# A change to a kernel

A Trainium2 kernel in raw Bass. Each change is traced through the code before it is run; then its result is given, and at the end why.

## The inputs

From the reference program:

~~~python
kernel_name = 'mk_adaln_d1_jaxref_r4_6be65d'
~~~

The reference program's inputs, by name, type and shape:

~~~text
L0_attn_x: float32 [2, 2048, 256]
L0_attn_Wq: float32 [256, 256]
L0_attn_Wk: float32 [256, 256]
L0_attn_Wv: float32 [256, 256]
L0_attn_Wo: float32 [256, 256]
L0_ffn_w1s: float32 [256, 1024]
L0_ffn_w2s: float32 [256, 1024]
L0_ffn_w3s: float32 [1024, 256]
L0_ffn_W1: float32 [8, 256, 1024]
L0_ffn_W2: float32 [8, 256, 1024]
L0_ffn_W3: float32 [8, 1024, 256]
L0_ffn_Wg: float32 [256, 8]
L0_c: float32 [2, 256]
L0_wmod: float32 [256, 1536]
~~~

## The kernel

This version passes the check below. Parts that the changes do not touch are left out, as marked.

~~~python
import concourse.bass as bass
from concourse import mybir
from contextlib import ExitStack
F32 = mybir.dt.float32
F32R = mybir.dt.float32r
BF16 = mybir.dt.bfloat16
F16 = mybir.dt.float16
I32 = mybir.dt.int32
U32 = mybir.dt.uint32
ALU = mybir.AluOpType
ACT = mybir.ActivationFunctionType
AX = mybir.AxisListType
ds = bass.ds
P = 128
B, S, D = 2, 2048, 256
T = B * S
KD = D // P
H, HD = 16, 16
F = 1024
KF = F // P
E = 8
CHUNKS = T // P
TILE = 256
SUB = TILE // P
STEPS = T // TILE
TILES_MAX = T // TILE + E
SORTED = (TILES_MAX + 1) * TILE
XROW = D + 2
EPS = 1e-5
MASKED = -1e30
RING = 3
QK_LOADS = 8
VROW = 50
VCOLS = 3 * HD + 1
PAIRS = H // 2
QUADS = H // 4
LOOPED = ((3, 15), (19, 28))
class OwnOrder:
    def __init__(self, eng, sem, passed=0):
        self.eng, self.sem, self.passed, self.n = eng, sem, passed, 0
    def __call__(self, ins):
        ins.then_inc(self.sem, 1)
        self.n += 1
    def wait(self):
        self.eng.wait_ge(self.sem, self.passed + self.n)
    def step(self, ins):
        self(ins)
        self.wait()
class Tensors:
    def __init__(self, nc, stack):
        self.nc, self.stack = nc, stack
    def sb(self, name, shape, dtype=F32):
        return self.stack.enter_context(self.nc.sbuf_tensor(name, shape, dtype))
    def ps(self, name, shape):
        return self.stack.enter_context(self.nc.psum_tensor(name, shape, F32))
    def sem(self, name):
        return self.stack.enter_context(self.nc.semaphore(name))
def rsqrt(nc, order, y, variance, v, t, g):
    n = y.shape[-1]
    order.step(nc.gpsimd.tensor_tensor(v, variance, g.eps[:, 0:n], ALU.add))
    order(nc.gpsimd.tensor_tensor(y, v, g.minus_half[:, 0:n], ALU.pow))
    order.step(nc.gpsimd.tensor_tensor(v, v, g.minus_half[:, 0:n], ALU.mult))
    order.step(nc.gpsimd.tensor_tensor(t, y, y, ALU.mult))
    order.step(nc.gpsimd.tensor_tensor(t, t, v, ALU.mult))
    order.step(nc.gpsimd.tensor_tensor(t, t, g.three_halves[:, 0:n], ALU.add))
    return nc.gpsimd.tensor_tensor(y, y, t, ALU.mult)
def apart(nc, g, cell=0):
    nc.vector.tensor_copy(g.scrap[:, cell:cell + 1], g.scrap[:, 1:2])
def apart_on_pool(nc, g, cell):
    return nc.gpsimd.tensor_tensor(g.scrap[:, cell:cell + 1], g.scrap[:, 1:2], g.scrap[:, 1:2], ALU.add)
def setup(nc, g, dram):
    with ExitStack() as stack:
# ... lines 73 to 78 left out
        zeros = g.zeros
# ... lines 80 to 83 left out
        silu_done, dve_own, pool_own, zeroed = (
            t.sem(n) for n in ("silu_done", "s_dve_own", "s_pool_own", "zeroed"))
        pad_out = g.pad_out
        with nc.Block() as block:
            @block.sync
            def _(sp):
# ... lines 90 to 101 left out
                sp.dma_start(dram["qk"].rearrange("a f t -> (a f) t")[:, 0:P].rearrange("(m p) t -> p m t", p=P),
                             zeros[:, 0:1, 0:P].broadcast_to([P, 8, P])).then_inc(pad_out, 16)
                sp.dma_start(dram["v"][0:P, :].rearrange("p (a b) -> p a b", a=2),
                             zeros[:, 0:2, 0:H * VROW // 4].rearrange("p a b -> p a b").bitcast(BF16)
# ... lines 106 to 135 left out
            @block.scalar
            def _(act):
                act.wait_ge(cond_in, 16)
                nc.scalar.activation(cond_e[:], cond[:], ACT.Exp, scale=-1.0).then_inc(act_done, 1)
                act.wait_ge(wq_in, 48)
                nc.scalar.activation(g.wqkv_hi[:, :, 0:D], wqkv[:, :, 0:D], ACT.Copy,
                                     scale=HD ** -0.5).then_inc(act_done, 1)
                nc.scalar.activation(g.wqkv_hi[:, :, D:3 * D], wqkv[:, :, D:3 * D], ACT.Copy).then_inc(act_done, 1)
            @block.vector
# ... lines 145 to 165 left out
            def _(pe):
                pe.wait_ge(silu_done, 1)
                pe.wait_ge(wmod_in, 16)
                for n in range(2 * KD):
                    for k in range(KD):
                        last = nc.tensor.matmul(col_ps[:, n * B:(n + 1) * B], wmod[:, k, n * P:(n + 1) * P],
                                                cond_silu[:, k, :], start=(k == 0), stop=(k == KD - 1))
                last.then_inc(col_done, 1)
def load_tokens(sp, g, dram, m, u):
    sp.dma_start(g.x[:, ds(m * SUB, SUB), 0:D],
                 dram["x"][ds(m * TILE, TILE), :].rearrange("(s p) d -> p s d", p=P)).then_inc(g.x_in[u], 16)
def project(nc, g, dram):
    with ExitStack() as stack:
        t = Tensors(nc, stack)
        xn = t.sb("xn", [P, 2, SUB, D])
# ... lines 181 to 186 left out
        mean_var = t.sb("mean_var", [P, 2, SUB, 2])
        newv = t.sb("newv", [P, 2, SUB])
        rstd = t.sb("rstd", [P, 2, SUB])
# ... lines 190 to 198 left out
        def steps(eng, body):
            with eng.Fori(0, STEPS // 2 - 2) as k:
                for u in range(2):
                    body(2 * k + u, u, k, None)
            for k in range(STEPS // 2 - 2, STEPS // 2):
                for u in range(2):
                    body(2 * k + u, u, k, 2 * k + u)
        def inside(n, ahead):
            return n is None or n + ahead < STEPS
        with nc.Block() as block:
# ... lines 209 to 232 left out
            def _(pool):
# ... lines 234 to 241 left out
                def find_rstd(m, u, passed):
                    order = OwnOrder(pool, s["pool_own"], passed)
                    pool.wait_ge(s["var_ready"], m + 1)
                    rsqrt(nc, order, rstd[:, u], mean_var[:, u, :, 1], newv[:, u], newt[:, u],
                          g).then_inc(s["rstd_ready"], 1)
                    return order.n
                per = 0
                for m in range(3):
                    per = find_rstd(m, m % 2, m * per)
                def body(n, u, k, last):
                    if inside(last, 3):
                        find_rstd(n + 3, 1 - u, (n + 3) * per)
                    pool.wait_ge(s["v_1"], n + 1)
                    for c in range(SUB):
                        last_ins = nc.gpsimd.tensor_tensor(
                            v_rows[:, u, c, :, 2 * HD:3 * HD], v_rest[:, c].rearrange("p (h d) -> p h d", h=H),
                            v_rows[:, u, c, :, HD:2 * HD], ALU.subtract)
                    last_ins.then_inc(s["v_split"], 1)
                steps(pool, body)
            @block.scalar
            def _(act):
                def evacuate_h(m, u, batch):
                    act.wait_ge(s["h_transposed"], m + 1)
                    for kd in range(KD):
                        sc = g.scale_a[:].rearrange("p b m -> p (b m)")[:, ds(batch * KD + kd, 1)]
                        sh = g.shift_a[:].rearrange("p b m -> p (b m)")[:, ds(batch * KD + kd, 1)]
                        nc.scalar.activation(h_t[:, u, kd], h_ps[:, kd], ACT.Identity, bias=sh, scale=sc)
                        last_ins = nc.scalar.activation(h_hi[:, u, kd], h_ps[:, kd], ACT.Identity, bias=sh, scale=sc)
                    last_ins.then_inc(s["hi_ready"], 1)
                for b in range(B):
                    act.wait_ge(s["rows_done"], b + 1)
                    nc.scalar.activation(g.gate_a[:, b, :], qk_ps[:, b, 0, 0:D], ACT.Copy)
                    nc.scalar.activation(g.shift_b[:, b, :], qk_ps[:, b, 0, D:2 * D], ACT.Copy)
# ... lines 275 to 278 left out
                def body(n, u, k, last):
                    if inside(last, 1):
                        evacuate_h(n + 1, 1 - u, (n + 1) // (STEPS // B))
                    act.wait_ge(s["qk_done"], n + 1)
                    act.wait_ge(qk_out[u], 16 * (k + 1))
                    for half in range(2):
                        last_ins = nc.scalar.activation(
                            qk[:, u, 0, 2 * half:2 * half + 2].rearrange("p m t -> p (m t)"),
                            qk_ps[:, u, half], ACT.Copy)
                    last_ins.then_inc(s["qk_hi"], 1)
                    act.wait_ge(s["v_done"], n + 1)
                    act.wait_ge(v_out[u], 16 * (k + 1))
                    nc.scalar.activation(v_rows[:, u, :, :, 0:HD], v_ps[:, u].rearrange("p c (h d) -> p c h d", h=H),
                                         ACT.Copy).then_inc(s["v_0"], 1)
                steps(act, body)
            @block.vector
            def _(dve):
                def take_stats(m, u, k, passed):
                    order = OwnOrder(dve, s["dve_own"], passed)
                    dve.wait_ge(x_in[u], 16 * (k + 1))
                    apart(nc, g)
                    for c in range(SUB):
                        order(nc.vector.bn_stats(stats[:, u, c], g.x[:, ds(m * SUB + c, 1), 0:D].rearrange("p a d -> p (a d)")))
                    order.wait()
                    apart(nc, g, cell=2)
                    for c in range(SUB):
                        last_ins = nc.vector.bn_aggr(mean_var[:, u, c], stats[:, u, c])
                    last_ins.then_inc(s["var_ready"], 1)
                    return order.n
                def normalise(m, u):
                    dve.wait_ge(s["rstd_ready"], m + 1)
                    for c in range(SUB):
                        last_ins = nc.vector.tensor_scalar(
                            xn[:, u, c], g.x[:, ds(m * SUB + c, 1), 0:D].rearrange("p a d -> p (a d)"),
                            mean_var[:, u, c, 0:1], rstd[:, u, c:c + 1], ALU.subtract, ALU.mult)
                    last_ins.then_inc(s["xn_ready"], 1)
                def rest_of_h(m, u):
                    dve.wait_ge(s["hi_ready"], m + 1)
                    nc.vector.tensor_tensor(h_lo[:, u], h_t[:, u], h_hi[:, u].bitcast(F32),
                                            ALU.subtract).then_inc(s["lo_ready"], 1)
                per = take_stats(0, 0, 0, 0)
                take_stats(1, 1, 0, per)
# ... lines 321 to 324 left out
                def body(n, u, k, last):
                    if inside(last, 1):
                        rest_of_h(n + 1, 1 - u)
                    if inside(last, 2):
                        dve.wait_ge(s["h_transposed"], n + 1)
                        normalise(n + 2, u)
                    if inside(last, 3):
                        take_stats(n + 3, 1 - u, k + 1 + u, (n + 3) * per)
                    dve.wait_ge(s["qk_hi"], n + 1)
                    for half in range(2):
                        last_ins = nc.vector.tensor_tensor(
                            qk[:, u, 1, 2 * half:2 * half + 2].rearrange("p m t -> p (m t)"), qk_ps[:, u, half],
                            qk[:, u, 0, 2 * half:2 * half + 2].rearrange("p m t -> p (m t)").bitcast(F32), ALU.subtract)
                    last_ins.then_inc(s["qk_split"], 1)
                    dve.wait_ge(s["v_0"], n + 1)
                    dve.wait_ge(s["v_split"], n + 2)
                    nc.vector.tensor_tensor(
                        v_rest[:].rearrange("p c (h d) -> p c h d", h=H),
                        v_ps[:, u].rearrange("p c (h d) -> p c h d", h=H), v_rows[:, u, :, :, 0:HD],
                        ALU.subtract).then_inc(s["v_rest_ready"], 1)
                    dve.wait_ge(s["v_rest_ready"], n + 3)
                    nc.vector.tensor_copy(v_rows[:, u, :, :, HD:2 * HD],
# ... lines 347 to 349 left out
            def _(pe):
                def transpose_h(m, u):
                    pe.wait_ge(s["xn_ready"], m + 1)
                    for kd in range(KD):
                        for c in range(SUB):
                            last_ins = nc.tensor.transpose(h_ps[:, kd, c * P:(c + 1) * P],
                                                           xn[:, u, c, kd * P:(kd + 1) * P], g.ident[:])
                    last_ins.then_inc(s["h_transposed"], 1)
                pe.wait_ge(g.wmod_rest_in, 16)
# ... lines 359 to 368 left out
                def body(n, u, k, last):
# ... lines 370 to 373 left out
                    for m in range(4):
                        products(nc, qk_ps[:, u, m // 2, (m % 2) * TILE:(m % 2 + 1) * TILE],
                                 [(g.wqkv_hi[:, kd, m * P:(m + 1) * P], g.wqkv_lo[:, kd, m * P:(m + 1) * P],
                                   h_hi[:, u, kd], h_lo[:, u, kd]) for kd in range(KD)], s["qk_done"] if m == 3 else None)
                    pe.wait_ge(s["v_rest_ready"], n + 1)
                    for c in range(SUB):
# ... lines 380 to 386 left out
def products(nc, out, operands, done):
    n = len(operands)
    for i, (l_hi, l_lo, r_hi, r_lo) in enumerate(operands):
        nc.tensor.matmul(out, l_lo, r_hi, start=(i == 0), stop=False)
        nc.tensor.matmul(out, l_hi, r_lo, start=False, stop=False)
        last = nc.tensor.matmul(out, l_hi, r_hi, start=False, stop=(i == n - 1))
    if done is not None:
        last.then_inc(done, 1)
    return last
def load_queries_and_keys(sp, g, dram, c, r):
    for part in range(4):
        rows = slice(part, P, 4)
        q = dram["qk"][part // 2, 0:D, ds(c * P + P, P)].rearrange("(h x) t -> x h t", x=2 * HD)
        k = dram["qk"][part % 2, D:2 * D, ds(c * P, 2 * P)].rearrange("(h x) t -> x h t", x=2 * HD)
        sp.dma_start(g.q_stack[rows, r].bitcast(F32), q).then_inc(g.qk_in[r], 16)
        sp.dma_start(g.k_stack[rows, r].bitcast(F32), k).then_inc(g.qk_in[r], 16)
def load_values(sp, g, dram, c, r):
    sp.dma_start(g.v_win[:, r], dram["v"][ds(c * P, 2 * P), :].rearrange("(w p) n -> p w n", p=P)
                 ).then_inc(g.v_in[r], 16)
def attend(nc, g, dram):
    with ExitStack() as stack:
        t = Tensors(nc, stack)
        q_stack, k_stack, v_win, qk_in, v_in = g.q_stack, g.k_stack, g.v_win, g.qk_in, g.v_in
        neg_max = t.sb("neg_max", [P, RING, 4])
        probs = t.sb("probs", [P, 2, 4, P])
        pt = t.sb("pt", [P, RING, 2, 4, P], F16)
        pt_prev = t.sb("pt_prev", [P, RING, 2, 4, P], F16)
        v_minus = t.sb("v_minus", [P, RING, H * VROW], BF16)
        wo_gated = t.sb("wo_gated", [P, B, KD, D])
        inverse = t.sb("inverse_sums", [P, 2, PAIRS])
        att_raw = t.sb("att_raw", [P, 2, PAIRS, HD])
        att = t.sb("att", [P, 2, PAIRS, HD])
        att_t = t.sb("att_t", [P, KD, P])
        stats = t.sb("stats2", [P, 6])
        mean_var = t.sb("mean_var2", [P, 2])
        newv = t.sb("newv2", [P, 1])
        rstd = t.sb("rstd2", [P, 1])
        newt = t.sb("newt2", [P, 1])
        xn = t.sb("xn2", [P, D])
        h = t.sb("h2", [P, RING, D])
        h_t = t.sb("h2_t", [P, KD, P])
        s_ps = t.ps("s_ps", [P, 2, 2, 512])
        pt_ps = t.ps("pt_ps", [P, 2, 512])
        o_ps = t.ps("o_ps", [P, 512])
        rows_ps = t.ps("rows_ps", [P, 512])
        h_out = [t.sem(f"h_out{r}") for r in range(RING)]
        zero_out, gates_own, wo_ready = t.sem("zero_out"), t.sem("gates_own"), t.sem("wo_ready")
        names = ("scored", "joined_ready", "max_ready", "exp_done", "p_transposed", "hi_done", "lo_done", "prev_done",
                 "pv_done", "v_minus_ready", "o_used", "att_ready", "att_transposed", "att_t_ready", "projected",
                 "x_ready", "stats_ready", "var_ready", "rstd_ready", "xn_ready", "h_ready", "h_transposed",
                 "h_t_ready", "logits_done", "logits_used", "pool_own")
        s = {n: t.sem("a_" + n) for n in names}
        last_n = QUADS * CHUNKS
        def chunks(body, eng):
            c = 0
            for first, after in LOOPED + ((CHUNKS + 3, None),):
                while c < first:
                    body(c, c % RING, c // RING, c // (CHUNKS // B))
                    c += 1
                if after is not None:
                    with eng.Fori(0, (after - first) // RING) as k:
                        for v in range(RING):
                            body(first + v + RING * k, (first + v) % RING, k + (first + v) // RING, first // (CHUNKS // B))
                    c = after
        def within(c, back=0, ahead=0):
            return not isinstance(c, int) or back <= c < CHUNKS + back - ahead
        def live(n):
            return not isinstance(n, int) or 0 <= n < last_n
        def flat(a):
            return a.rearrange("p a d -> p (a d)")
        def quad(p):
            return s_ps[:, p % 2].rearrange("p b (h w t) -> p (b h) w t", h=2, w=2)
        with nc.Block() as block:
            @block.sync
            def _(sp):
                for c in range(1, RING):
                    for u in range(2):
                        stores = 2 if c < RING - 1 else STEPS // 2 + 1
                        sp.wait_ge(g.qk_out[u], 16 * stores)
                        sp.wait_ge(g.v_out[u], 16 * stores)
# ... lines 467 to 469 left out
                def pad(name, width, c):
                    rows = dram[name].rearrange("(a s p) d -> p a s d", p=P, s=SUB)
                    sp.dma_start(rows[:, :, c], g.zeros[:, c:c + 1, 0:width].broadcast_to(
                        [P, SORTED // TILE, width])).then_inc(zero_out, 16)
                def body(c, r, turn, batch):
                    if within(c, ahead=RING):
                        sp.wait_ge(s["scored"], QUADS * (c + 1))
                        load_queries_and_keys(sp, g, dram, c + RING, r)
                    if within(c, ahead=RING - 1):
                        if not (isinstance(c, int) and c == 0):
                            sp.wait_ge(s["pv_done"], QUADS * c + 3)
                        load_values(sp, g, dram, c + RING - 1, (r + RING - 1) % RING)
                    if within(c, back=3):
                        sp.wait_ge(s["h_ready"], c - 2)
                        sp.dma_start(dram["h_rows"][ds((c - 3) * P, P), :], h[:, r, :]
                                     ).then_inc(h_out[r], 16)
                    if isinstance(c, int) and c < 2:
                        pad("h_sorted", D, c)
                    if isinstance(c, int) and CHUNKS - 3 <= c < CHUNKS - 1:
                        pad("x_sorted", XROW, c - (CHUNKS - 3))
                    if isinstance(c, int) and c == CHUNKS - 1:
                        load_weights(sp, g, dram["w1s"], dram["w2s"], dram["w3s"], g.shared_in)
                chunks(body, sp)
                for r in range(RING):
                    sp.wait_ge(h_out[r], 16 * ((CHUNKS - 1 - r) // RING + 2))
                sp.wait_ge(zero_out, 16 * 2 * SUB)
            @block.gpsimd
            def _(pool):
                for name, n in (("exp_done", 3), ("p_transposed", 2), ("lo_done", 2), ("pv_done", 3), ("o_used", 2),
                                ("att_transposed", 1), ("logits_used", 1)):
                    pool.sem_inc(s[name], n)
                for r in range(RING):
                    pool.sem_inc(h_out[r], 16)
                OWN = 8
                def select_prev(n, slot):
                    pool.wait_ge(s["lo_done"], n + 1 + 2)
                    pool.wait_ge(s["pv_done"], n + 1)
                    if not (isinstance(n, int) and n == 0):
                        pool.wait_ge(s["prev_done"], n)
                    apart_on_pool(nc, g, 6)
                    nc.gpsimd.affine_select(
                        out=pt_prev[:, slot].rearrange("p s h t -> p (s h) t"),
                        in_=pt[:, slot].rearrange("p s h t -> p (s h) t"),
                        compare_op=ALU.is_gt, fill=0.0, base=0, pattern=[[0, 8], [-1, P]],
                        channel_multiplier=1).then_inc(s["prev_done"], 1)
                def rstd_first(c):
                    order = OwnOrder(pool, s["pool_own"], OWN * (c - 2))
                    pool.wait_ge(s["var_ready"], c - 1)
                    order.step(nc.gpsimd.tensor_tensor(newv[:], mean_var[:, 1:2], g.eps[:, 0:1], ALU.add))
                    order(nc.gpsimd.tensor_tensor(rstd[:], newv[:], g.minus_half[:, 0:1], ALU.pow))
                    order.step(nc.gpsimd.tensor_tensor(newv[:], newv[:], g.minus_half[:, 0:1], ALU.mult))
                    assert order.n == 3
                def rstd_rest(c):
                    order = OwnOrder(pool, s["pool_own"], OWN * (c - 2) + 3)
                    order.step(nc.gpsimd.tensor_tensor(newt[:], rstd[:], rstd[:], ALU.mult))
                    order.step(nc.gpsimd.tensor_tensor(newt[:], newt[:], newv[:], ALU.mult))
                    order.step(nc.gpsimd.tensor_tensor(newt[:], newt[:], g.three_halves[:, 0:1], ALU.add))
                    order.step(nc.gpsimd.tensor_tensor(rstd[:], rstd[:], newt[:], ALU.mult))
                    pool.sem_inc(s["rstd_ready"], 1)
                    assert order.n == 4
                def modulate(c, r, turn, batch):
                    order = OwnOrder(pool, s["pool_own"], OWN * (c - 3) + 7)
                    pool.wait_ge(s["xn_ready"], c - 2)
                    apart_on_pool(nc, g, 4)
                    order.step(nc.gpsimd.tensor_tensor(xn[:], xn[:], g.scale_b[:, batch], ALU.mult))
                    pool.wait_ge(h_out[r], 16 * turn)
                    apart_on_pool(nc, g, 5)
                    nc.gpsimd.tensor_tensor(h[:, r], xn[:], g.shift_b[:, batch],
                                            ALU.add).then_inc(s["h_ready"], 1)
                    assert order.n == 1
                def body(c, r, turn, batch):
                    for p in range(QUADS):
                        k = QUADS * c + p
                        if live(k - 1):
                            select_prev(k - 1, (r + p + 2) % RING)
                        if p == 1 and within(c, back=3):
                            modulate(c, r, turn, (c - 3) // (CHUNKS // B) if isinstance(c, int) else batch)
                        if p == 2 and within(c, back=2):
                            rstd_first(c)
                        if p == 3 and within(c, back=2):
                            rstd_rest(c)
                chunks(body, pool)
            @block.scalar
            def _(act):
                def exps(n, p, slot):
                    act.wait_ge(s["max_ready"], n + 1)
                    act.wait_ge(s["p_transposed"], n + 1)
                    for i in range(4):
                        ins = nc.scalar.activation(probs[:, p % 2, i], quad(p)[:, i, 1],
                                                   ACT.Exp, bias=neg_max[:, slot, i:i + 1])
                    ins.then_inc(s["exp_done"], 1)
                exps(0, 0, 0)
                def body(c, r, turn, batch):
                    for p in range(QUADS):
                        k = QUADS * c + p
                        if live(k + 1):
                            exps(k + 1, p + 1, (r + p + 1) % RING)
                        if p == 1 and within(c):
                            act.wait_ge(v_in[r], 16 * (turn + 1))
                            act.wait_ge(s["pv_done"], QUADS * (c - RING + 1) + 3 if not isinstance(c, int) or c >= RING
                                        else 3)
                            nc.scalar.activation(v_minus[:, r], v_win[:, r, 1], ACT.Copy, scale=-1.0
                                                 ).then_inc(s["v_minus_ready"], 1)
                        if live(k):
                            act.wait_ge(s["p_transposed"], k + 1 + 2)
                            act.wait_ge(s["pv_done"], k + 1)
                            nc.scalar.activation(flat(pt[:, (r + p) % RING, 0]), pt_ps[:, p % 2],
                                                 ACT.Copy).then_inc(s["hi_done"], 1)
                        if p == 2 and within(c, back=3):
                            act.wait_ge(s["h_transposed"], c - 2)
                            nc.scalar.activation(h_t[:].rearrange("p k t -> p (k t)"), rows_ps[:, 0:D],
                                                 ACT.Copy).then_inc(s["h_t_ready"], 1)
                        if p == 3 and within(c, back=1):
                            act.wait_ge(s["att_transposed"], c + 1)
                            nc.scalar.activation(att_t[:].rearrange("p k t -> p (k t)"), rows_ps[:, 0:D],
                                                 ACT.Copy).then_inc(s["att_t_ready"], 1)
                chunks(body, act)
            @block.vector
            def _(dve):
                pick = g.pick[:].bitcast(U32).unsqueeze(1).broadcast_to([P, 4, P])
                def join(n, p):
                    windows = quad(p)
                    nc.vector.copy_predicated(windows[:, :, 1], pick, windows[:, :, 0]).then_inc(s["joined_ready"], 1)
                def row_max(n, p, slot):
                    dve.wait_ge(s["joined_ready"], n + 1)
                    dve.wait_ge(s["exp_done"], n + 1)
                    nc.vector.tensor_reduce(neg_max[:, slot, :], quad(p)[:, :, 1],
                                            AX.X, ALU.max, negate=True).then_inc(s["max_ready"], 1)
                def low(n, p, slot):
                    dve.wait_ge(s["hi_done"], n + 1)
                    nc.vector.tensor_tensor(flat(pt[:, slot, 1]), pt_ps[:, p % 2], flat(pt[:, slot, 0]),
                                            ALU.subtract).then_inc(s["lo_done"], 1)
                def sum_parts(c, half):
                    dve.wait_ge(s["pv_done"], QUADS * c + 2 * half + 2 + 3)
                    o = o_ps[:, 0:PAIRS * VROW].rearrange("p (h c) -> p h c", h=PAIRS)
                    nc.vector.tensor_reduce(
                        att_raw[:, half], o[:, :, 0:3 * HD].rearrange("p h (a d) -> p h d a", a=3), AX.X, ALU.add)
                    nc.vector.reciprocal(inverse[:, half], o[:, :, 3 * HD]).then_inc(s["o_used"], 1)
                def divide(c, half):
                    dve.wait_ge(s["o_used"], 2 * c + half + 1 + 2)
                    if half == 0:
                        dve.wait_ge(s["att_transposed"], c + 1)
                    nc.vector.tensor_tensor(
                        att[:, half], att_raw[:, half], inverse[:, half].unsqueeze(2).broadcast_to([P, PAIRS, HD]),
                        ALU.mult).then_inc(s["att_ready"], 1)
                def add_to_x(c):
                    x = flat(g.x[:, ds(c - 2, 1), 0:D])
                    dve.wait_ge(s["projected"], c - 1)
                    nc.vector.tensor_tensor(x, rows_ps[:, D:2 * D], x, ALU.add).then_inc(s["x_ready"], 1)
                def statistics(c):
                    dve.wait_ge(s["x_ready"], c - 1)
                    apart(nc, g)
                    nc.vector.bn_stats(stats[:], flat(g.x[:, ds(c - 2, 1), 0:D])).then_inc(s["stats_ready"], 1)
                def variance(c):
                    dve.wait_ge(s["stats_ready"], c - 1)
                    apart(nc, g, cell=2)
                    nc.vector.bn_aggr(mean_var[:], stats[:]).then_inc(s["var_ready"], 1)
                def normalise(c):
                    dve.wait_ge(s["rstd_ready"], c - 2)
                    if not (isinstance(c, int) and c == 3):
                        dve.wait_ge(s["h_ready"], c - 3)
                    nc.vector.tensor_scalar(xn[:], flat(g.x[:, ds(c - 3, 1), 0:D]), mean_var[:, 0:1], rstd[:],
                                            ALU.subtract, ALU.mult).then_inc(s["xn_ready"], 1)
                def keep_logits(c):
                    dve.wait_ge(s["logits_done"], c - 2)
                    nc.vector.tensor_copy(flat(g.logits[:, ds(c - 3, 1), :]), rows_ps[:, D:D + E]
                                          ).then_inc(s["logits_used"], 1)
                gates_order = OwnOrder(dve, gates_own)
                def bound_gate(rows, scratch):
                    order = gates_order
                    sign, size = (scratch[:, i * B * D:(i + 1) * B * D].rearrange("p (b d) -> p b d", b=B)
                                  for i in range(2))
                    order.step(nc.vector.tensor_scalar(sign, rows[:], 0.0, 2.0, ALU.is_ge, ALU.mult))
                    order.step(nc.vector.tensor_scalar(sign, sign, 1.0, None, ALU.subtract))
                    order.step(nc.vector.tensor_tensor(size, rows[:], sign, ALU.mult))
                    order.step(nc.vector.tensor_scalar(size, size, 0.25, None, ALU.max))
                    order.step(nc.vector.tensor_tensor(rows[:], size, sign, ALU.mult))
                for n in range(2):
                    dve.wait_ge(s["scored"], n + 1)
                    join(n, n)
                    row_max(n, n, n)
                bound_gate(g.gate_a, g.raw)
                for b in range(B):
                    wo_ins = nc.vector.tensor_tensor(wo_gated[:, b], g.wo[:], g.gate_a[:, b:b + 1, :].broadcast_to(
                        [P, KD, D]), ALU.mult)
                wo_ins.then_inc(wo_ready, 1)
                def body(c, r, turn, batch):
                    for p in range(QUADS):
                        k = QUADS * c + p
                        if p == 0 and within(c, back=1):
                            sum_parts(c - 1, 0)
                        if p == 2 and within(c, back=1):
                            sum_parts(c - 1, 1)
                        if live(k + 2):
                            dve.wait_ge(s["scored"], k + 3)
                        if live(k - 1):
                            low(k - 1, p + 1, (r + p + 2) % RING)
                        if p == 3 and within(c, back=3):
                            if isinstance(c, int) and c == CHUNKS + 2:
                                bound_gate(g.gate_b, probs[:].rearrange("p r i t -> p (r i t)"))
                                gates_order.step(nc.vector.tensor_tensor(g.gate_step[:], g.gate_b[:, 1, :],
                                                                         g.gate_b[:, 0, :], ALU.subtract))
                            keep_logits(c)
                        if live(k + 2):
                            join(k + 2, p)
                        if live(k + 2):
                            row_max(k + 2, p, (r + p + 2) % RING)
                        if p == 0 and within(c, back=3):
                            normalise(c)
                        if p == 0 and within(c, back=1):
                            divide(c - 1, 0)
                        if p == 1 and within(c, back=2):
                            add_to_x(c)
                            statistics(c)
                        if p == 2 and within(c, back=2):
                            variance(c)
                        if p == 2 and within(c, back=1):
                            divide(c - 1, 1)
                chunks(body, dve)
            @block.tensor
            def _(pe):
                def scores(n, p, r, turn, no_prev):
                    if p == 0:
                        pe.wait_ge(qk_in[r], 16 * QK_LOADS * (turn + 1))
                    if not (isinstance(n, int) and n < 2):
                        pe.wait_ge(s["exp_done"], n + 2)
                    for a in range(2):
                        if no_prev:
                            nc.tensor.matmul(s_ps[:, p % 2, a], g.identb[:], g.mask[:], start=True, stop=False)
                        rows = slice(a * P // 2, (a + 1) * P // 2)
                        for i in range(2):
                            ins = nc.tensor.matmul(s_ps[:, p % 2, a, i * 2 * P:(i + 1) * 2 * P],
                                                   q_stack[rows, r, 2 * p + i], k_stack[rows, r, 2 * p + i],
                                                   start=not no_prev, stop=(not no_prev or i == 1))
                    ins.then_inc(s["scored"], 1)
                def transpose_probs(n, p):
                    pe.wait_ge(s["exp_done"], n + 1 + 3)
                    pe.wait_ge(s["lo_done"], n + 1)
                    for i in range(4):
                        ins = nc.tensor.transpose(pt_ps[:, p % 2, i * P:(i + 1) * P], probs[:, p % 2, i], g.ident[:])
                    ins.then_inc(s["p_transposed"], 1)
# ... lines 711 to 731 left out
                def transpose_rows(rows, done):
                    for kd in range(KD):
                        ins = nc.tensor.transpose(rows_ps[:, kd * P:(kd + 1) * P], rows[:, kd * P:(kd + 1) * P],
                                                  g.ident[:])
                    ins.then_inc(s[done], 1)
                def multiply_rows(rows_t, w, n, done):
                    for kd in range(KD):
                        ins = nc.tensor.matmul(rows_ps[:, D:D + n], rows_t[:, kd], w(kd),
                                               start=(kd == 0), stop=(kd == KD - 1))
                    ins.then_inc(s[done], 1)
                for p in range(3):
                    scores(p, p, 0, 0, True)
                def body(c, r, turn, batch):
                    first, next_first = (isinstance(i, int) and i % (CHUNKS // B) == 0 for i in (c, c + 1))
                    for p in range(QUADS):
                        k = QUADS * c + p
                        if live(k):
                            transpose_probs(k, p)
                        if p == 3 and within(c, back=3):
                            pe.wait_ge(s["h_t_ready"], c - 2)
                            multiply_rows(h_t, lambda kd: g.wg[:, kd], E, "logits_done")
                        if live(k - 2):
                            if p < 2:
                                weigh(c - 1, k - 2, p + 2, (r + 2) % RING, (r + p + 1) % RING)
                            else:
                                weigh(c, k - 2, p - 2, r, (r + p + 1) % RING)
                        if p == 0 and within(c, back=2):
                            pe.wait_ge(s["att_t_ready"], c - 1)
                            pe.wait_ge(s["logits_used"], c - 1 if isinstance(c, int) and c < 3 else c - 2)
                            if isinstance(c, int) and c == 2:
                                pe.wait_ge(wo_ready, 1)
                            at = (c - 2) // (CHUNKS // B) if isinstance(c, int) else batch
                            multiply_rows(att_t, lambda kd: wo_gated[:, at, kd], D, "projected")
                        if p == 2 and within(c, back=3):
                            pe.wait_ge(s["h_ready"], c - 2)
                            if within(c, back=2):
                                pe.wait_ge(s["x_ready"], c - 1)
                            transpose_rows(h[:, r], "h_transposed")
                        if p == 0:
                            if live(k + 3):
                                scores(k + 3, 3, r, turn, first)
                        elif live(k + 3):
                            scores(k + 3, p - 1, (r + 1) % RING, turn + (r + 1) // RING, next_first)
                        if p == 3 and within(c, back=1):
                            pe.wait_ge(s["att_ready"], 2 * c)
                            if within(c, back=3):
                                pe.wait_ge(s["logits_used"], c - 1)
                            transpose_rows(att[:].rearrange("p a h d -> p (a h d)"), "att_transposed")
                chunks(body, pe)
def route(nc, g, dram):
    with ExitStack() as stack:
        t = Tensors(nc, stack)
        less_eight = t.sb("less_eight", [P, E])
        top = t.sb("top", [P, CHUNKS])
        onehot = t.sb("onehot", [P, CHUNKS, E])
        held = t.sb("held", [P, CHUNKS, E])
        counts = t.sb("counts", [P, CHUNKS, E])
        sums = t.sb("count_sums", [P, 2, CHUNKS // 2 + CHUNKS, E])
        whole = t.sb("whole", [P, E], I32)
# ... lines 791 to 797 left out
        with nc.Block() as block:
            @block.sync
            def _(sp):
                load_rows(sp, g, dram, "h_rows", 0)
            @block.scalar
            def _(act):
                for i in range(3):
                    act.wait_ge(g.shared_in, 48)
                    cols = slice(i * KD * F, (i + 1) * KD * F)
                    nc.scalar.activation(g.w_hi[:, 0, cols], g.raw[:, cols], ACT.Copy).then_inc(hi_done, 1)
            @block.gpsimd
            def _(pool):
# ... lines 810 to 819 left out
                for i in range(1, 3):
                    pool.wait_ge(hi_done, i + 1)
                    cols = slice(i * KD * F, (i + 1) * KD * F)
                    nc.gpsimd.tensor_tensor(g.w_lo[:, 0, cols], g.raw[:, cols], g.w_hi[:, 0, cols].bitcast(F32),
                                            ALU.subtract).then_inc(lo_done, 1)
                pool.wait_ge(lo_done, 2)
            @block.vector
            def _(dve):
                order = OwnOrder(dve, own)
                wide = [P, CHUNKS, E]
                order.step(nc.vector.tensor_reduce(top[:], g.logits[:], AX.X, ALU.max))
# ... lines 831 to 833 left out
                experts = less_eight[:].unsqueeze(1).broadcast_to(wide)
                order.step(nc.vector.tensor_tensor(held[:], onehot[:], experts, ALU.mult))
                order.step(nc.vector.tensor_reduce(top[:], held[:], AX.X, ALU.min))
                nc.vector.tensor_tensor(onehot[:], experts, top[:].unsqueeze(2).broadcast_to(wide),
                                        ALU.is_equal).then_inc(chosen, 1)
                dve.wait_ge(hi_done, 1)
                order(nc.vector.tensor_tensor(g.w_lo[:, 0, 0:KD * F], g.raw[:, 0:KD * F],
                                              g.w_hi[:, 0, 0:KD * F].bitcast(F32), ALU.subtract))
                dve.wait_ge(ranked, 1)
                flat = lambda a: a.rearrange("p c e -> p (c e)")
                order(nc.vector.tensor_copy(flat(counts[:]), count_ps[:, 0:CHUNKS * E]))
                C0, E0 = CHUNKS // 2, E // 2
                order.step(nc.vector.tensor_copy(flat(sums[:, 0, C0:]), count_ps[:, 0:CHUNKS * E]))
                now, d = 0, 1
                while d < CHUNKS:
# ... lines 849 to 864 left out
                order(nc.vector.tensor_scalar(bounds[:, 1:], tile_sums[:, at, E0:], float(STEPS), None, ALU.add))
                order.step(nc.vector.tensor_tensor(tiles[:], tile_sums[:, at, E0:], tiles[:], ALU.subtract))
                order(nc.vector.tensor_copy(g.bounds[:], bounds[:]))
                order(nc.vector.tensor_scalar(tiles[:], tiles[:], float(TILE), None, ALU.mult))
                order.step(nc.vector.tensor_tensor(sums[:, now, C0:], sums[:, now, C0:], counts[:], ALU.subtract))
                order.step(nc.vector.tensor_tensor(sums[:, now, C0:], sums[:, now, C0:],
# ... lines 871 to 877 left out
            def _(pe):
                pe.wait_ge(chosen, 1)
                pe.wait_ge(eight_ready, 2)
                flat = onehot[:].rearrange("p c e -> p (c e)")
                nc.tensor.matmul(rank_ps[:, 0:CHUNKS * E], g.before[:], flat, start=True, stop=True)
                nc.tensor.matmul(count_ps[:, 0:CHUNKS * E], g.ones[:], flat, start=True, stop=True).then_inc(ranked, 1)
def load_rows(sp, g, dram, source, at):
    sp.dma_start(g.rows[:], dram[source][ds(at, TILE), :].rearrange("(s p) d -> p s d", p=P)
                 ).then_inc(g.rows_in, 16)
def load_weights(eng, g, w1, w2, w3, done):
    for i, w in enumerate((w1, w2, w3)):
        n = w.shape[1]
        eng.dma_start(g.raw[:, i * KD * F:(i + 1) * KD * F].rearrange("p (k n) -> p k n", n=n),
                      w.rearrange("(k p) n -> p k n", p=P)).then_inc(done, 16)
PIECES = 8
PIECE = 3 * KD * F // PIECES
def experts(nc, g, dram):
    with ExitStack() as stack:
# ... lines 896 to 917 left out
        def tiles(eng, body, before=None):
# ... lines 919 to 922 left out
            def expert(e, slot, more):
                first = eng.value_load(g.bounds[0:1, ds(e, 1)], min_val=STEPS, max_val=STEPS + TILES_MAX - 1)
                end = eng.value_load(g.bounds[0:1, ds(e + 1, 1)], min_val=STEPS + 1, max_val=STEPS + TILES_MAX)
                if before:
                    before(e)
                body(first, slot, e + 1 if more else None, True, False)
                with eng.If(end > first + 1):
                    with eng.Fori(first + 1, end) as i:
                        body(i, slot, None, True, False)
# ... lines 932 to 936 left out
        def load_next_weights(pool, e):
            load_weights(pool, g, *(dram[n][ds(e, 1)].rearrange("a k n -> (a k) n") for n in ("W1", "W2", "W3")),
                         s["raw_in"])
        with nc.Block() as block:
# ... lines 941 to 962 left out
            def _(pool):
# ... lines 964 to 969 left out
                def scatter(name, index, rows, done):
                    for c in range(SUB):
                        nc.gpsimd.indirect_dma_start(
                            out=dram[name][:, :],
                            out_offset=bass.IndirectOffsetOnAxis(ap=index[:, c:c + 1], axis=0),
                            in_=rows[:, c, :], in_offset=None).then_inc(s[done], 16)
                def scatter_h(i):
                    if not (isinstance(i, int) and i == 0):
                        pool.wait_ge(s["scattered"], SUB * 16 * i)
                    pool.wait_ge(s["rows_in"], 16 * (i + 1))
                    apart_on_pool(nc, g, 2)
                    nc.gpsimd.tensor_copy(index_h[:], g.slots[:, ds(i * SUB, SUB)]).then_inc(s["index_h_ready"], 1)
                    pool.wait_ge(s["index_h_ready"], i + 1)
                    apart_on_pool(nc, g, 3)
                    scatter("h_sorted", index_h, rows, "scattered")
# ... lines 985 to 1007 left out
            @block.scalar
            def _(act):
                def evacuate_h(i):
                    act.wait_ge(s["h_transposed"], i + 1)
                    nc.scalar.activation(h_hi[:], h_ps[:], ACT.Copy).then_inc(s["h_hi_ready"], 1)
                def body(i, slot, nxt, routed, last):
                    def high(j):
                        act.wait_ge(s["mul_done"], KF * i + j + 1 + 4)
                        nc.scalar.activation(a_hi[:, j], a[:, j % 3], ACT.Copy).then_inc(s["a_hi_done"], 1)
                    for j in range(KF):
                        act.wait_ge(s["gu_done"], KF * i + j + 1)
                        act.wait_ge(s["mul_done"], KF * i + j - 1 + 4)
                        nc.scalar.activation(gelu[:, j % 2], gu_ps[:, j % 4, 0:TILE], ACT.Gelu).then_inc(s["gelu_done"], 1)
                        if j:
                            high(j - 1)
                        if nxt is not None:
                            if j == 0:
                                act.wait_ge(s["raw_in"], 48 * (nxt + 1))
                            cols = slice(j * PIECE, (j + 1) * PIECE)
                            nc.scalar.activation(g.w_hi[:, 1 - slot, cols], g.raw[:, cols],
# ... lines 1028 to 1033 left out
            def _(dve):
                def rest_of_h(i):
                    dve.wait_ge(s["h_hi_ready"], i + 1)
                    nc.vector.tensor_tensor(h_lo[:], h_ps[:], h_hi[:].bitcast(F32), ALU.subtract).then_inc(s["h_ready"], 1)
                def body(i, slot, nxt, routed, last):
                    def low(j):
                        dve.wait_ge(s["a_hi_done"], KF * i + j + 1)
                        nc.vector.tensor_tensor(a_lo[:, j], a[:, j % 3], a_hi[:, j].bitcast(F32),
                                                ALU.subtract).then_inc(s["a_ready"], 1)
                    for j in range(KF):
                        dve.wait_ge(s["gelu_done"], KF * i + j + 1)
                        dve.wait_ge(s["a_ready"], KF * i + j - 2 + 4)
                        nc.vector.tensor_tensor(a[:, j % 3], gelu[:, j % 2], gu_ps[:, j % 4, TILE:2 * TILE],
                                                ALU.mult).then_inc(s["mul_done"], 1)
                        if j:
                            low(j - 1)
# ... lines 1050 to 1085 left out
            def _(pe):
                def transpose_h(i):
                    pe.wait_ge(s["rows_in"], 16 * (i + 1))
                    for kd in range(KD):
                        for c in range(SUB):
                            ins = nc.tensor.transpose(h_ps[:, kd, c * P:(c + 1) * P], rows[:, c, kd * P:(kd + 1) * P],
                                                      g.ident[:])
                    ins.then_inc(s["h_transposed"], 1)
                def weights(slot, which, k, cols, n):
                    at = which * KD * F + k * n
                    cols = slice(at + cols.start, at + cols.stop)
                    return g.w_hi[:, slot, cols], g.w_lo[:, slot, cols]
                def body(i, slot, nxt, routed, last):
                    for j in range(KF):
                        if j == 0:
                            pe.wait_ge(s["h_ready"], i + 1)
                        pe.wait_ge(s["mul_done"], KF * i + j + 1)
                        cols = slice(j * P, (j + 1) * P)
# ... lines 1104 to 1122 left out
    def __init__(self, t):
        self.x = t.sb("x_res", [P, CHUNKS, XROW])
        self.ident = t.sb("ident", [P, P])
        self.eps = t.sb("eps", [P, SUB])
        self.minus_half = t.sb("minus_half", [P, SUB])
        self.three_halves = t.sb("three_halves", [P, SUB])
        self.logits = t.sb("logits", [P, CHUNKS, E])
        self.scrap = t.sb("scrap", [P, 8])
        self.gate_b = t.sb("gate_b", [P, B, D])
        self.raw = t.sb("w_raw", [P, 3 * KD * F])
        self.shared_in = t.sem("shared_in")
        self.gate_step = t.sb("gate_step", [P, D])
# ... lines 1135 to 1138 left out
        self.zeros = t.sb("zeros", [P, SUB, XROW])
# ... lines 1140 to 1161 left out
    def for_experts(self, t):
        self.slots = t.sb("slots", [P, CHUNKS], U32)
        self.bounds = t.sb("bounds", [P, E + 1], I32)
        self.w_hi = t.sb("w_hi", [P, 2, 3 * KD * F], F32R)
        self.w_lo = t.sb("w_lo", [P, 2, 3 * KD * F], F32R)
        self.rows = t.sb("rows", [P, SUB, D])
        self.rows_in = t.sem("rows_in")
        self.before = t.sb("before", [P, P])
        self.ones = t.sb("ones", [P, P])
def adaln_block(nc, dram, stages=9):
    for name, shape, dtype in (("qk", [2, 2 * D, T + P], F32), ("v", [T + P, H * VROW], BF16),
                               ("h_rows", [T, D], F32), ("h_sorted", [SORTED, D], F32),
                               ("x_sorted", [SORTED, XROW], F32)):
        dram[name] = nc.dram_tensor(name + "_scratch", shape, dtype, kind="Internal").ap()
# ... lines 1176 to 1187 left out
_INPUTS = {"x": "L0_attn_x", "wq": "L0_attn_Wq", "wk": "L0_attn_Wk", "wv": "L0_attn_Wv", "wo": "L0_attn_Wo",
           "w1s": "L0_ffn_w1s", "w2s": "L0_ffn_w2s", "w3s": "L0_ffn_w3s", "W1": "L0_ffn_W1", "W2": "L0_ffn_W2",
           "W3": "L0_ffn_W3", "wg": "L0_ffn_Wg", "c": "L0_c", "wmod": "L0_wmod"}
def kernel(**inputs):
# ... lines 1192 to 1197 left out
    for short, name in _INPUTS.items():
# ... lines 1199 to 1204 left out
        dram[short] = nc.dram_tensor("in_" + short, a.shape, mybir.dt.from_np(a.dtype), kind="ExternalInput").ap()
    dram["out"] = nc.dram_tensor("out_0_dram", (T + TILE, D), mybir.dt.float32, kind="ExternalOutput").ap()
# ... lines 1207 to 1210 left out
~~~

## The check

Each version is built for the chip and then run in the instruction-level simulator with its race detector on. The run must end, and the outputs must be finite and agree with the reference within bounds. A version can fail by a data race, a semaphore race, a deadlock, NaN or inf, wrong values, a read of memory that it has not written, or a refusal by the build. The simulator fills memory that was never written with NaN and refuses most reads of bytes that still belong to an earlier tile. The race detector takes semaphore waits and drains, with what follows from them, as order. Queue order serves between TensorE's matmuls and transposes, except in the row-tile case below; on another engine it does not order a compute instruction's write after an earlier compute instruction's read, whatever the distance. It also counts as data races, when nothing orders them, two engines on one PSUM bank and 32-partition quadrant, reads included; two matmuls from different row tiles of one tiling mode into one bank and quadrant; and two Pool instructions in which different Q7 cores both read or both write the same 16 partitions, the cores being counted from each operand's start partition. A wait on an engine's compute instruction covers its earlier compute instructions. Most reads of SBUF or PSUM bytes last written under another tensor's name are refused, padding included.

## Change 1, to the kernel above

~~~diff
--- before.py
+++ after.py
@@ -421,6 +421,7 @@
         mean_var = t.sb("mean_var2", [P, 2])
         newv = t.sb("newv2", [P, 1])
         rstd = t.sb("rstd2", [P, 1])
+        minus_mean = t.sb("minus_mean2", [P, 1])
         newt = t.sb("newt2", [P, 1])
         xn = t.sb("xn2", [P, D])
         h = t.sb("h2", [P, RING, D])
@@ -500,7 +501,7 @@
                     pool.sem_inc(s[name], n)
                 for r in range(RING):
                     pool.sem_inc(h_out[r], 16)
-                OWN = 8
+                OWN = 9
                 def select_prev(n, slot):
                     pool.wait_ge(s["lo_done"], n + 1 + 2)
                     pool.wait_ge(s["pv_done"], n + 1)
@@ -525,10 +526,12 @@
                     order.step(nc.gpsimd.tensor_tensor(newt[:], newt[:], newv[:], ALU.mult))
                     order.step(nc.gpsimd.tensor_tensor(newt[:], newt[:], g.three_halves[:, 0:1], ALU.add))
                     order.step(nc.gpsimd.tensor_tensor(rstd[:], rstd[:], newt[:], ALU.mult))
-                    pool.sem_inc(s["rstd_ready"], 1)
-                    assert order.n == 4
+                    order.step(nc.gpsimd.tensor_tensor(newv[:], mean_var[:, 0:1], rstd[:], ALU.mult))
+                    nc.gpsimd.tensor_tensor(minus_mean[:], g.zeros[:, 0, 0:1], newv[:], ALU.subtract
+                                            ).then_inc(s["rstd_ready"], 1)
+                    assert order.n == 5
                 def modulate(c, r, turn, batch):
-                    order = OwnOrder(pool, s["pool_own"], OWN * (c - 3) + 7)
+                    order = OwnOrder(pool, s["pool_own"], OWN * (c - 3) + 8)
                     pool.wait_ge(s["xn_ready"], c - 2)
                     apart_on_pool(nc, g, 4)
                     order.step(nc.gpsimd.tensor_tensor(xn[:], xn[:], g.scale_b[:, batch], ALU.mult))
@@ -570,6 +573,12 @@
                                         else 3)
                             nc.scalar.activation(v_minus[:, r], v_win[:, r, 1], ACT.Copy, scale=-1.0
                                                  ).then_inc(s["v_minus_ready"], 1)
+                        if p == 0 and within(c, back=3):
+                            act.wait_ge(s["rstd_ready"], c - 2)
+                            if not (isinstance(c, int) and c == 3):
+                                act.wait_ge(s["h_ready"], c - 3)
+                            nc.scalar.activation(xn[:], flat(g.x[:, ds(c - 3, 1), 0:D]), ACT.Identity,
+                                                 bias=minus_mean[:], scale=rstd[:]).then_inc(s["xn_ready"], 1)
                         if live(k):
                             act.wait_ge(s["p_transposed"], k + 1 + 2)
                             act.wait_ge(s["pv_done"], k + 1)
@@ -624,12 +633,6 @@
                     dve.wait_ge(s["stats_ready"], c - 1)
                     apart(nc, g, cell=2)
                     nc.vector.bn_aggr(mean_var[:], stats[:]).then_inc(s["var_ready"], 1)
-                def normalise(c):
-                    dve.wait_ge(s["rstd_ready"], c - 2)
-                    if not (isinstance(c, int) and c == 3):
-                        dve.wait_ge(s["h_ready"], c - 3)
-                    nc.vector.tensor_scalar(xn[:], flat(g.x[:, ds(c - 3, 1), 0:D]), mean_var[:, 0:1], rstd[:],
-                                            ALU.subtract, ALU.mult).then_inc(s["xn_ready"], 1)
                 def keep_logits(c):
                     dve.wait_ge(s["logits_done"], c - 2)
                     nc.vector.tensor_copy(flat(g.logits[:, ds(c - 3, 1), :]), rows_ps[:, D:D + E]
@@ -674,8 +677,6 @@
                             join(k + 2, p)
                         if live(k + 2):
                             row_max(k + 2, p, (r + p + 2) % RING)
-                        if p == 0 and within(c, back=3):
-                            normalise(c)
                         if p == 0 and within(c, back=1):
                             divide(c - 1, 0)
                         if p == 1 and within(c, back=2):
~~~

### Trace

1. Hunks in order.
- New SBUF tensor `minus_mean2`, [P, 1].
- `OWN` goes from 8 to 9.
- `rstd_rest`: `pool.sem_inc(s["rstd_ready"], 1)` goes. In come a step `newv = mean_var[:, 0:1] * rstd` and an instruction `minus_mean = g.zeros[:, 0, 0:1] - newv` that carries the increment of `rstd_ready`.
- `modulate`: its base goes from +7 to +8.
- Scalar engine, p == 0: waits on `rstd_ready` and `h_ready`, then an Identity activation from `g.x` into `xn`, bias `minus_mean`, scale `rstd`, increment of `xn_ready`.
- Vector engine: `normalise` and its call go, with their waits on `rstd_ready` and `h_ready`.

2. Pool's own counter. For chunk m = c-2, `rstd_first` starts at 9m and adds 3. `rstd_rest` starts at 9m+3 and adds 5, giving 9m+8. `modulate` for chunk m, one trip later at p == 1, starts at 9m+8 and adds 1, giving 9(m+1). The next `rstd_first` comes at p == 2 of that trip with base 9(m+1). The waits run 1, 2, 3 (the pow's increment is the second), then 4 to 8, then 9, and `assert order.n == 5` holds. The counts agree.

3. Operands. `minus_mean`, `rstd` and `newv` are all [P, 1] fp32 in SBUF. `g.zeros[:, 0, 0:1]` is also [P, 1], and `pad` in this same block reads that tensor under its own name. Its fill lies in partly omitted `setup`, where its DMAs already read it. The Scalar engine computes func(scale*in + bias) with per-partition pointers, as the Trainium skill states in "ScalarE: Activation LUTs". So xn = rstd*x - mean*rstd, the old value up to rounding. `flat` is defined in `attend` before the blocks. The growth is small.

4. Is `minus_mean` complete when read? `newv` is written by a stepped instruction, so the subtract reads it finished. The subtract's completion raises `rstd_ready`. `rstd` was stepped before. At c = 3 the Scalar engine waits for `rstd_ready` 1, raised by `rstd_rest(2)`; at c = 20 for 18; at c = 34 for 32. RAW is closed by `act.wait_ge(s["rstd_ready"], c - 2)`.

5. Can Pool overwrite `rstd`, `newv` or `minus_mean` too early? In trip c, `modulate(c)` at p == 1 waits for `xn_ready` c-2, which is the activation of this trip. `rstd_first(c)` follows at p == 2. The activation itself followed `rstd_ready`, so Pool's subtract is covered as well. At c = 2 no earlier chunk exists.

6. `xn`: the activation of trip c writes over bytes that `modulate(c-1)` read for `h`. `h_ready` c-3 is that instruction's increment, and the Scalar engine waits for it from c = 4 on. `g.x` of chunk c-3 was last written by `add_to_x(c-1)`; x_ready, stats_ready, var_ready and rstd_ready lead from there to the activation.

7. Could the new Scalar wait close a cycle? At trip c it needs `rstd_rest(c-1)`, which needs `variance(c-1)` at p == 2, and Pool needs `lo_done` of n = 4(c-1)+2. Those need the Scalar copy of that n, issued in trip c-1. `row_max(4c)`, before `variance(c-1)`, waits for `exp_done` 4c+1, which with the initial 3 means exps through n = 4c-3, also earlier. No line leads back to the waiting activation.

8. The removed Vector waits remain. `mean_var` is a single buffer, and `variance(c)` writes it for chunk c-2. Pool reads it in `rstd_first` and now again in `rstd_rest`. The old `normalise(c)` at p == 0 waited for `rstd_ready` c-2, so Pool was done with the previous chunk before `variance(c)` at p == 2. What orders this now?

Middle trip, c = 10: `sum_parts(9, 1)` at p == 2 waits for `pv_done` 43, the product of n = 39. That product uses `pt_prev` from `select_prev(39)`, issued on Pool at trip 10, p = 0, after `rstd_rest(9)`. The wait inside `weigh` is left out, but the product has to follow `prev_done`. On that footing a wait covers Pool's earlier reads, and the middle trips are ordered.

9. The tail. CHUNKS = 32, and `variance` runs while 2 <= c < 34. At c = 33, `within(c, back=1)` needs c < 33, so no `sum_parts` and no `divide`. k = 132 exceeds `last_n` = 128, so `low`, `join` and `row_max` are absent. The Vector waits up to `variance(33)` are `projected` 32, then `x_ready` 32 and `stats_ready` 32, both its own.

`projected` 32 comes from the tensor engine at trip 33, p = 0. That waits for `att_t_ready` 32, raised by the Scalar copy at trip 32, p == 3, and for `logits_used` 31, which after the initial 1 is `keep_logits(32)`. The Scalar engine's latest `rstd_ready` wait before that copy is 30, from `rstd_rest(31)`. Its wait for 31 comes in trip 33, after the copy.

10. Does another line in trip 32 reach `rstd_rest(32)`? `keep_logits(32)` waits for `logits_done` 30; that needs `h_t_ready` 30, `h_transposed` 30 and `h_ready` 30, which is `modulate(32)` on Pool at p == 1. Pool's `rstd_first(32)` is at p == 2 and `rstd_rest(32)` at p == 3, both later. `select_prev(127)`, the last one live, is at p == 0, earlier too. `att_ready` 64 comes from `divide(31, 1)`, fed by `pv_done` 131, again with nothing from Pool past p == 0.

So in `rstd_first(32)` the read of `mean_var[:, 1:2]`, and in `rstd_rest(32)` that of `mean_var[:, 0:1]`, have no order before `bn_aggr(mean_var[:], stats[:])` in `variance(33)`. The only order between them runs the other way for `variance(32)`, through `var_ready` 31. This is a write after read across two engines.

11. Other effects of the lost waits: `xn` is no longer touched by the Vector engine, and its `stats` buffer is guarded by its own `var_ready`-independent sequence as before. At c = 33, `bn_stats` overwrites `stats` after `bn_aggr` of trip 32; `projected` 32 hangs on `att_ready` from `divide(31, 1)`, issued after that aggregation, so it is covered.

12. Weighing. The arithmetic, counters and new buffer hold, and no deadlock appears. The missing order at trip 33 exists on every schedule as far as semaphores go, and a detector that goes by waits should report it even if Pool in fact finishes in time. Forecast: a data race on `mean_var2` between Pool's reads for chunk 30 and the Vector write for chunk 31.

Verdict before the run: it fails with a data race (chance of passing: 8 in 100).

### Result

The version failed with a data race.

~~~text
RaceCondition: Single-core race (core 0)
WRITE(mean_var2) without proper synchronization with prior op READ(mean_var2) which is Pool instruction #817, but this WRITE is only synchronized with Pool instructions through #816.
Prior Instruction I-2511 :  PL TensorTensor wait:S[a_var_ready]>=31 out=[dt.float32@newv2_set:[[1, 128], [1, 1]]] in=[dt.float32@mean_var2_set+1:[[2, 128], [1, 1]], dt.float32@eps_set:[[2, 128], [1, 1]]] op=AluOpType.add  update:S[a_pool_own]++1
Current Instruction I-4628 : DVE BNStatsAggregate out=[dt.float32@mean_var2_set:[[2, 128], [1, 2]]] in=[dt.float32@stats2_set:[[6, 128], [1, 6]]]  update:S[a_var_ready]++1
~~~

## Trying a fix

Step 10 found it: Pool #817, I-2511, is the `rstd_first(32)` read behind `a_var_ready` 31, and I-4628 is `variance(33)`, ordered only through #816. The Vector engine must again wait for `rstd_ready` c-2, best at the write itself, which covers both Pool reads.

~~~diff
--- before.py
+++ after.py
@@ -632,4 +632,6 @@
                 def variance(c):
                     dve.wait_ge(s["stats_ready"], c - 1)
+                    if not (isinstance(c, int) and c == 2):
+                        dve.wait_ge(s["rstd_ready"], c - 2)
                     apart(nc, g, cell=2)
                     nc.vector.bn_aggr(mean_var[:], stats[:]).then_inc(s["var_ready"], 1)
~~~

`rstd_rest(c-1)` raises `rstd_ready` to c-2 after both reads of `mean_var`, so `variance(33)` waits for 31. The new wait could close a cycle, but Pool needs only Vector work up to p == 3 of trip c-1, and the old wait stood earlier, at p == 0. `stats` stays ordered through `projected`, and `xn` through `h_ready` and `xn_ready`. What remains is a second fault hidden behind the race, or rounding on the new Scalar path; both look unlikely. Chance of passing: 89 in 100.

The patched version failed with a data race.

~~~text
PsumBankConflict: PSUM bank conflict (core 0): PE WRITE(rows_ps) and the earlier DVE READ(rows_ps) both use PSUM bank 7, partitions 0-31, and nothing orders them: the earlier instruction is DVE instruction #990 and engine PE is only synchronized with DVE instructions through #989. Two engines may not access one 2048-byte PSUM bank within the same 32-partition quadrant at the same time, reads included and whether or not their bytes overlap (here partitions 0-127 on DVE and 0-127 on PE): the bank is one single-ported RAM per partition and the hardware does not arbitrate. On trn2 the NEFF runs to completion and NRT reports TRAINIUM_NC_ERROR_TYPE_PSUM_COLLISION (NRT_EXEC_COMPLETED_WITH_ERR, code 1004), a colliding read can return corrupted data and a colliding Activation or DVE write is mostly dropped; measured for every pairing of a PE write, an Activation read or write and a DVE read or write in one block, clean across quadrants and across banks. Order the two with a semaphore wait, or put them on different banks. (neuron-cc's scheduler fences such pairs, in a pass concourse does not r
~~~

### A second try, on top of the first

The race on `mean_var2` is gone, and another fault that it hid now shows. The message, cut at its end, has a PE write to `rows_ps` not ordered after DVE read #990. By the code these are `transpose_rows(h[:, r], "h_transposed")` at c = 34 and `keep_logits(33)`. There `within(c, back=2)` is false, so PE waits only for `h_ready` 32. That once led through `modulate(34)` and `xn_ready` 32 to the Vector `normalise(34)`, issued after `keep_logits(33)`; the change raises `xn_ready` on the Scalar engine and drops this path. Up to trip 33 the wait for `x_ready` covers the earlier read. The repair has to supply `logits_used` c-2: at c = 34 that is 32, the initial 1 plus 31 increments from `keep_logits(3)` to `keep_logits(33)`.

~~~diff
--- before.py
+++ after.py
@@ -770,4 +770,6 @@
                             if within(c, back=2):
                                 pe.wait_ge(s["x_ready"], c - 1)
+                            else:
+                                pe.wait_ge(s["logits_used"], c - 2)
                             transpose_rows(h[:, r], "h_transposed")
                         if p == 0:
~~~

The `else` arm is built only at c = 34. `logits_used` 32 comes from `keep_logits(33)`, whose `logits_done` 31 PE raises in trip 33, so no cycle arises and the bank is free before the transpose. The Scalar copy into `h_t` and the last logits follow through PE. Reuse of `h` by Pool still rests on `lo_done` and the later `transpose_probs`. A further order lost with `normalise` is the remaining risk, judged small. Chance of passing: 87 in 100.

The patched version passed the check.

The run confirms both waits together: the order after Pool's reads of `mean_var` and the order on `rows_ps` at trip 34. The second wait was not run alone, and the patched version was not run on a chip. The patch cures both faults and keeps the change whole. The first try's "must again wait for `rstd_ready`" is too strong: two buffers for `mean_var`, with matching waits, could serve as well. The second try's "has to supply `logits_used` c-2" is too strong in the same way: any wait that covers `keep_logits(33)` would order the bank.

## Why change 1 failed

Before the change, `dve.wait_ge(s["rstd_ready"], c - 2)` in `normalise(c)` at p == 0 kept `variance(c)` at p == 2 behind Pool's reads of the single buffer. The rule comes from the check: a write after another engine's read needs a semaphore wait that covers that read, or a chain of waits and drains that leads to it.

The second rule is also the check's: two engines on one PSUM bank and 32-partition quadrant need an order, reads included. Before the change, the Vector engine's queue placed `normalise(34)` after `keep_logits(33)`, and a wait on an engine's compute instruction covers its earlier compute instructions.

A chip is exposed too: the Trainium skill's architecture overview says engines run in parallel and are ordered only by semaphores, so Pool could read the next chunk's statistics. Actual timing on a chip: not run.

The trace in hindsight. Steps 8 to 10 decided it, and the first message confirms the tail pair. Step 2 is false in "The waits run 1, 2, 3": the pow is recorded without a wait, so the waits are 1, 3, then 4 to 8, then 9. Step 8's middle trips rest on the left-out `weigh`; the first run's message names the pair at trip 33 and none of theirs. Step 11 lists other effects of the lost waits but misses the `rows_ps` conflict at trip 34, which the first try's run showed and the patched version closes.

To carry over. When a consumer moves to another engine, list each buffer and PSUM bank that its removed waits and queue place kept ordered, and follow every one through the final trips, where the guards of other work have switched off.
